# A change to a kernel

A Trainium2 kernel in raw Bass. Each change is traced through the code before it is run; then its result is given, and at the end why.

## The inputs

From the reference program:

~~~python
kernel_name = 'mk_early_fusion_d1_tok_img768_r4_755968'
~~~

The reference program's inputs, by name, type and shape:

~~~text
x: float32 [32, 64, 64, 3]
txt: float32 [32, 32, 192]
L0_tok_W: float32 [768, 192]
L0_tok_b: float32 [192]
L0_tok_pos_emb: float32 [16, 192]
L0_attn_Wq: float32 [192, 192]
L0_attn_bq: float32 [192]
L0_attn_Wk: float32 [192, 192]
L0_attn_bk: float32 [192]
L0_attn_Wv: float32 [192, 192]
L0_attn_bv: float32 [192]
L0_attn_Wo: float32 [192, 192]
L0_attn_bo: float32 [192]
L0_ffn_gate_w: float32 [8, 192]
L0_ffn_w13: float32 [8, 1024, 192]
L0_ffn_w2: float32 [8, 192, 512]
L0_ffn_norm_w: float32 [8, 192]
~~~

## The kernel

This version passes the check below. Parts that the changes do not touch are left out, as marked.

~~~python
from contextlib import ExitStack
import numpy as np
import concourse.bass as bass
from concourse import mybir
F32 = mybir.dt.float32
F32R = mybir.dt.float32r
BF16 = mybir.dt.bfloat16
U32 = mybir.dt.uint32
ALU = mybir.AluOpType
ACT = mybir.ActivationFunctionType
AX = mybir.AxisListType
P = 128
B, IMG, PATCH, CH = 32, 64, 16, 3
NPATCH = (IMG // PATCH) ** 2
PDIM = PATCH * PATCH * CH
PK = PDIM // P
NTXT = 32
S = NPATCH + NTXT
D = 192
D0, D1 = P, D - P
HEADS, HD = 12, 16
N = B * S
HALF = 64
GROUPS = 4
GT = 3
GP = 4
NT = GROUPS * GT
NPAIR = GROUPS * GP
GTOK = GT * P
E, H = 8, 512
MH = H // P
CAP = -(-5 * 2 * N // (4 * E))
CC, CR = 4, CAP // 4
ROW = D + E + 2
W_COL, ID_COL, RMS_COL = D, D + E, D + E + 1
FAR = 1.0e5
LN_EPS, RMS_EPS = 1e-5, 1e-6
assert CAP == 480 and N == 1536 and GTOK == 2 * S * GP
ORDER = [0, 2, 4, 6, 1, 3, 5, 7, 8, 10, 9, 11]
VCOLS = np.concatenate([np.arange(h * HD, (h + 1) * HD) for h in ORDER])
EVEN_ODD = np.concatenate([np.arange(h * HD, (h + 1) * HD) for h in ORDER[0::2] + ORDER[1::2]])
MULTIPLIED = {0: 2, 2: 3, 3: 4, 4: 5, 5: 6, 6: 7, 7: 8, 9: 9, 10: 10, 11: 11}
X_TURNED = {j - 1: t for j, t in MULTIPLIED.items() if t >= GT}
TURNED = {0: 1, **{j + 1: t for j, t in MULTIPLIED.items()}}
PROJECTED = {GP * (t // GT) + t % GT + 3: t for t in range(NT)}
STATISTICS = {1: 1, 4: 2, 7: 3}
ROUTED = {6: 0, 10: 1, 14: 2, 16: 3}
SCATTERED = {7: (0,), 8: (1,), 9: (2,), 11: (3,), 12: (4,), 13: (5,), 15: (6, 7), 16: (8,)}
LATE = 9
HALVED = (E - 1,)
STEPS = [2 * MH if e in HALVED else MH for e in range(E)]
FIRST = [sum(STEPS[:e]) for e in range(E + 1)]
BATCHES = [(0, 1, 2), (3, 4, 5), (6, 7, 8), (9,), (10, 11)]
EXP0, POW0 = 0, E
ONE0, EPS0 = POW0 + 2 * GT, POW0 + 2 * GT + 3
# ... lines 56 to 58 left out
SMALL = SPARE0 + CC
def shape_constants():
# ... lines 61 to 77 left out
    experts = np.tile(np.arange(E, dtype=np.float32), (P, 1))
    small = RMS_EPS / 4
    line = [-0.5] * GT + [0.5] * GT + [1.0, 1.0 + small, 1.0] + [LN_EPS, small * LN_EPS, LN_EPS] + [-1.0] * GT
    power = np.tile(np.array(line, np.float32), (P, 1))
# ... lines 82 to 86 left out
    c["places"] = np.tile(np.arange(CAP, dtype=np.float32), (P, 1))
    return c
def last_tile(j):
    return GT * (j // GP) + min(j % GP, GT - 1)
def pairs_for(t):
    return GP * (t // GT) + t % GT + 2
def part(e, i):
    return slice(i // MH * CAP // 2, (i // MH + 1) * CAP // 2) if e in HALVED else slice(0, CAP)
def build(nc, patches, hinit, posb, tokb, tokw, wqkg, wv, wo, wot, gate, w13, w2, normw,
          rope, mask, small, order, ident, places, out):
    slots = nc.dram_tensor("slots", (E * CAP, ROW), F32, kind="Internal").ap()
    with ExitStack() as ctx:
        def sb(name, shape, dt=F32):
            return ctx.enter_context(nc.sbuf_tensor(name, shape, dt))
        def sem(name):
            return ctx.enter_context(nc.semaphore(name))
# ... lines 103 to 108 left out
        small_sb = sb("small_sb", [P, SMALL])
# ... lines 110 to 137 left out
        zn = blank[0:CR, o0 + 2 * CC * D:o0 + 2 * CC * D + CC * 2 * P].rearrange("p (c d) -> p c d", c=CC)
# ... lines 139 to 143 left out
        zs = keys[0:CR, 0:E * CC * ROW].rearrange("p (e c r) -> p e c r", e=E, c=CC)
        h_all = sb("h_all", [P, NT, D])
# ... lines 146 to 157 left out
        sm = sb("sm", [P, HEADS * S])
        mx = sb("mx", [P, HEADS])
        pr = sb("pr", [P, 2, HEADS, HALF])
        pT = sb("pT", [P, 2, HEADS // 2, P])
        rden = sb("rden", [P, HEADS])
        att = sb("att", [P, 2 * P])
        oT = sb("oT", [P, 2, 2, GTOK])
        st2 = sb("st2", [P, 6])
        mv2 = sb("mv2", [P, GT, 2])
        vp = sb("vp", [P, 2, 3])
        dev2 = sb("dev2", [P, NT, 3])
        rows = sb("rows", [P, NT, ROW])
        first = sb("first", [P, GT])
        late_z = [xn[:, 0, :], xn[:, 1, :], qp[:, 0:2 * P]]
        gx = sb("gx", [P, NT, E])
        lg = sb("lg", [P, NT, E])
        top = sb("top", [P, NT, E])
        choice = sb("choice", [P, NT, E], U32)
        chosen = sb("chosen", [P, GT, 2])
# ... lines 177 to 201 left out
        sc = [ctx.enter_context(nc.psum_tensor(f"scores{i}", [P, 2, 512], F32)) for i in range(2)]
        b4 = ctx.enter_context(nc.psum_tensor("bank4", [P, 512], F32))
        b5 = ctx.enter_context(nc.psum_tensor("bank5", [P, 512], F32))
        b6 = ctx.enter_context(nc.psum_tensor("bank6", [P, 512], F32))
        b7 = ctx.enter_context(nc.psum_tensor("bank7", [P, 512], F32))
        up_bank = [sc[0][:, 0, :], sc[0][:, 1, :], sc[1][:, 0, :], sc[1][:, 1, :]]
        qk_o, attn_o = b4[:, 0:2 * D + E], [b7[:, 0:P], b7[:, P:2 * P]]
        q_o, k_o = sc[1][:, 0, 0:3 * P], sc[1][:, 1, 0:2 * P]
        v_o, x_o = b5[:, 0:D], [b5[:, 0:P], b5[:, P:2 * P]]
        val_o = b6[:, 0:HEADS * (HD + 1)]
        proj_o, gate_o, pos_o = b7[:, 0:D + E], b7[:, 2 * P:3 * P], b6[:, 2 * P:3 * P]
        s_idle = sem("idle_operand_ready")
        s_patch = [sem(f"patches{g}_in") for g in range(GROUPS)]
        s_tokw = sem("tokw_in"); s_posb = sem("posb_in"); s_tokb = sem("tokb_in")
        s_h0 = [sem(f"text{t}_in") for t in range(GT)]; s_h = sem("other_text_in")
        s_ident = sem("ident_in"); s_small = sem("small_in")
        s_wqkg = [sem("wqkg0_in"), sem("wqkg1_in")]
        s_rope = [sem(f"rope_phase{i}_in") for i in range(GT)]
        s_mask = sem("mask_in"); s_order = sem("order_in")
        s_wv = [sem("wv0_in"), sem("wv1_in")]
        s_wo = [sem("wo0_in"), sem("wo1_in")]
# ... lines 223 to 244 left out
        s_vp2 = sem("variance2_ready"); s_pw = sem("rstd2_rms_ready"); s_row = sem("row_ready")
# ... lines 246 to 252 left out
        s_zs = [sem(f"rows_of_expert{e}_in") for e in range(E)]
        s_zn = sem("z_scaled"); s_zt = sem("z_turned"); s_zh = sem("z_high"); s_z = sem("z_ready")
# ... lines 255 to 296 left out
            def load_w13(e):
                at = s_raw[e % 2]
                sp.dma_start(rawa_sb[e % 2], w13[e * D:e * D + P, :]).then_inc(at, 16)
                for lo in (0, D1):
                    sp.dma_start(rawb_sb[e % 2][lo:lo + D1, :], w13[e * D + P:(e + 1) * D, :]).then_inc(at, 16)
            def load_w2(e):
                sp.dma_start(w2_sb[:, e % 2, :, :],
                             w2[e * H:(e + 1) * H, :].rearrange("(m p) d -> p m d", p=P)).then_inc(s_w2[e % 2], 16)
# ... lines 305 to 309 left out
            def residual(lo, hi):
                sp.wait_ge(s_res, hi)
                sp.dma_start(ho[:, lo:hi, :], h_all[:, lo:hi, :]).then_inc(s_h_out, 16)
            residual(0, 6)
            residual(6, 9)
            def gather(e):
                sp.dma_start(zs[:, e, :, :],
                             slots[e * CAP:(e + 1) * CAP, :].rearrange("(c p) r -> p c r", p=CR)).then_inc(s_zs[e], 16)
# ... lines 318 to 332 left out
        def _(pe):
            def stay_warm(n):
                for _ in range(n):
                    pe.matmul(sc[0][:, 0, :], idle_sb[:, 0:P], idle_sb[:, :], start=True, stop=True)
            def patch_product(g, bank):
                for k in range(PK):
                    mm = pe.matmul(bank[:, 0:D], patch_sb[:, k, g * P:(g + 1) * P], tokw_sb[:, k, :],
                                   start=(k == 0), stop=(k == PK - 1))
                mm.then_inc(s_pe_tok, 1)
            def turn_x(t):
                pe.wait_ge(s_xn, t + 1)
                if t >= 1:
                    pe.wait_ge(s_xT, t)
                for n in range(2):
                    mm = pe.transpose(x_o[n], xn[:, t % 2, n * P:(n + 1) * P], ident_sb[:, :])
                mm.then_inc(s_xt, 1)
            def qk_product(t):
                pe.wait_ge(s_xT, t + 1)
                if t >= 1:
                    pe.wait_ge(s_rot, t)
                g, lo = (t // GT) % 2, (t % GT) * P
                pe.matmul(qk_o, xT[:, 0, g, lo:lo + P], wqkg0_sb[:, :], start=True, stop=False)
                pe.matmul(qk_o, xT[0:D1 + 1, 1, g, lo:lo + P], wqkg1_sb[:, :], start=False, stop=True).then_inc(s_qkp, 1)
# ... lines 356 to 368 left out
            def v_product(j):
                pe.wait_ge(s_xT, max([GT] + [t + 1 for i, t in X_TURNED.items() if i <= j]))
                if j >= 1:
                    pe.wait_ge(s_v, 2 * j)
                g, lo = (j // GP) % 2, (j % GP) * 2 * S
                for two in range(2):
                    for n, w in enumerate((wv0_sb, wv1_sb)):
                        for odd in range(2):
                            mm = pe.matmul(v_o[odd * HALF:odd * HALF + S, two * D // 2:(two + 1) * D // 2],
                                           xT[0:(P, D1 + 1)[n], n, g, lo + two * S:lo + (two + 1) * S],
                                           w[:, odd * D // 2:(odd + 1) * D // 2], start=(n == 0), stop=(n == 1))
                mm.then_inc(s_vp, 1)
            def scores(j):
                pe.wait_ge(s_qT, last_tile(j) + 1)
                pe.wait_ge(s_kbd, 4 * (last_tile(j) + 1))
                if j >= 1:
                    pe.wait_ge(s_sh, j)
                bank = sc[0]
                g, at = (j // GP) % 2, (j % GP) * 2 * S
# ... lines 388 to 401 left out
            def turn_probs(j):
                pe.wait_ge(s_exp, j + 1)
                for p in range(HEADS // 2):
                    mm = pe.transpose(sc[1][:, p // 3, (p % 3) * P:(p % 3 + 1) * P],
                                      pr[:, j % 2, 2 * p:2 * p + 2, :].rearrange("p a b -> p (a b)"), ident_sb[:, :])
                    if p % 3 == 2:
                        mm.then_inc(s_pt, 1)
            def values(j):
                pe.wait_ge(s_pT, 2 * (j + 1))
                pe.wait_ge(s_v, 2 * (j + 1))
                if j >= 1:
                    pe.wait_ge(s_att, j)
                if j >= GP + 1:
                    pe.wait_ge(s_posr, 4 if j == NPAIR - 1 else (j - 1) // GP)
                w = 2 * (HD + 1)
                for p in range(HEADS // 2):
                    for two in range(2):
                        lo = two * HALF
                        mm = pe.matmul(val_o[lo:lo + HALF, p * w:(p + 1) * w], pT[:, j % 2, p, lo:lo + HALF],
                                       vbd[:, j % 2, two, p, :, :].rearrange("p a b -> p (a b)"), start=True, stop=True)
                mm.then_inc(s_pv, 1)
            def turn_attention(j):
                pe.wait_ge(s_att, j + 1)
                if j >= 1:
                    pe.wait_ge(s_oT, j)
                for n in range(2):
                    mm = pe.transpose(attn_o[n][:, 0:HALF + S], att[0:HALF + S, n * P:(n + 1) * P], ident_sb[0:HALF + S, 0:HALF + S])
                mm.then_inc(s_ot, 1)
            def project(t):
                pe.wait_ge(s_oT, pairs_for(t))
                if t >= 1:
                    pe.wait_ge(s_lg, t)
                else:
                    pe.wait_ge(s_wogc, 2)
                g, lo = (t // GT) % 2, (t % GT) * P
                pe.matmul(proj_o, oT[:, 0, g, lo:lo + P], wo0_sb[:, :], start=True, stop=False)
                pe.matmul(proj_o, oT[0:D1 + 1, 1, g, lo:lo + P], wo1_sb[:, :], start=False, stop=True).then_inc(s_proj, 1)
            def positions(b, bank):
                pe.wait_ge(s_hots, b + 1)
                if b >= 1:
                    pe.wait_ge(s_posr, b)
                pe.wait_ge(s_att, (5, 9, 13, 15, 16)[b])
                n = len(BATCHES[b])
                at = BATCHES[b][0] % GT
                for i in range(n):
                    for q in range(i):
                        pe.matmul(bank[:, i * E:(i + 1) * E], every_sb[:, :], hots[:, at + q, :], start=(q == 0), stop=False)
                    pe.matmul(bank[:, i * E:(i + 1) * E], before_sb[:, :], hots[:, at + i, :], start=(i == 0), stop=True)
                for q in range(n):
                    mm = pe.matmul(bank[:, n * E:(n + 1) * E], every_sb[:, :], hots[:, at + q, :], start=(q == 0), stop=(q == n - 1))
                mm.then_inc(s_pos, 1)
# ... lines 453 to 482 left out
            for j in range(NPAIR + 2):
# ... lines 484 to 498 left out
                if j >= 2:
                    pe.wait_ge(s_wogc, 2)
                    if any(i < j for i in PROJECTED):
                        pe.wait_ge(s_lg, max(t + 1 for i, t in PROJECTED.items() if i < j))
                    turn_attention(j - 2)
                if j == 0:
# ... lines 505 to 507 left out
                    pe.matmul(gate_o[:, 0:E], mean_sb[:, :], gate_sb[:, 0, :], start=True, stop=False)
                    pe.matmul(gate_o[:, 0:E], mean_sb[0:D1, :], gate_sb[0:D1, 1, :], start=False, stop=True).then_inc(s_gmean, 1)
                if j == 1:
                    for n in range(2):
# ... lines 512 to 519 left out
                    if j >= 1:
                        pe.wait_ge(s_pT, 2 * j)
                    turn_qk(TURNED[j])
                if j in PROJECTED:
                    project(PROJECTED[j])
                if j in X_TURNED:
                    pe.wait_ge(s_v, 2 * j)
                    turn_x(X_TURNED[j])
                if j in ROUTED:
                    positions(ROUTED[j], pos_o)
            def turn(e):
                pe.wait_ge(s_zn, e + 1)
                if e >= 1:
                    pe.wait_ge(s_z, 2 * e)
                for n, bank in enumerate((b4, b5)):
                    for c in range(CC):
                        mm = pe.transpose(bank[:, c * CR:(c + 1) * CR], zn[:, c, n * P:(n + 1) * P],
                                          ident_sb[0:CR, 0:CR])
                    mm.then_inc(s_zt, 1)
# ... lines 539 to 557 left out
            def down(e, c, parts):
                par = e % 2
                o = (b6, b7)[c // 2][0:CR, (c % 2) * D:(c % 2 + 1) * D]
                if e == E - 1:
                    o = (b6, b7, b4, b5)[c][0:CR, 0:D]
                if c < 2 and parts[0] == 0:
                    pe.wait_ge(s_w2[par], 16 * (e // 2 + 1))
                if len(parts) == MH and e in HALVED:
                    pe.wait_ge(s_hT, FIRST[e] + MH)
                for m in parts:
                    mm = pe.matmul(o, hT[:, m, c * CR:(c + 1) * CR], w2_sb[:, par, m, :], start=(m == 0), stop=(m == MH - 1))
                return mm
            def expert(e):
# ... lines 571 to 588 left out
                if e not in HALVED:
                    if e >= 1:
                        pe.wait_ge(s_yw, CC * (e - 1) + 2)
                    down(e, 0, (0, 1, 2))
                    if e >= 1:
                        pe.wait_ge(s_yw, CC * e)
                    down(e, 2, (0, 1, 2))
                    pe.wait_ge(s_hT, FIRST[e + 1])
# ... lines 597 to 602 left out
                elif e + 1 < E:
                    pe.wait_ge(s_yw, CC * e)
                    down(e, 2, (0, 1, 2))
                    pe.wait_ge(s_hT, FIRST[e + 1])
# ... lines 607 to 614 left out
            def late_product(t):
                pe.wait_ge(s_latez, t - LATE + 1)
                pe.wait_ge(s_onehot, t - LATE + 1)
                for n, bank in enumerate((b4, b5)):
                    mm = pe.matmul(bank[:, 0:CAP], late_z[t - LATE][:, n * P:(n + 1) * P], late_hot[:, t - LATE, :],
                                   start=(t == LATE), stop=(t == NT - 1))
                    if t == NT - 1:
                        mm.then_inc(s_zt, 1)
            stay_warm(2)
            pe.wait_ge(s_v, 2 * NPAIR)
            late_product(9)
            stay_warm(6)
            positions(4, pos_o)
            stay_warm(4)
            late_product(10)
            pe.wait_ge(s_zn, 1)
            for n, bank in enumerate((b4, b5)):
                for c in range(CC):
                    pe.matmul(bank[:, c * CR:(c + 1) * CR], zn[:, c, n * P:(n + 1) * P], ident_sb[0:CR, 0:CR],
                              start=False, stop=False)
            late_product(11)
            for e in range(E):
                expert(e)
        @block.scalar
        def _(act):
            act.dma_start(h_all[:, 0, :], hinit[:, 0, :]).then_inc(s_h0[0], 16)
            act.dma_start(posb_sb[:, :], posb).then_inc(s_posb, 16)
            act.dma_start(tokb_sb[:, :], tokb).then_inc(s_tokb, 16)
            act.dma_start(ident_sb[:, :], ident).then_inc(s_ident, 16)
            act.dma_start(small_sb[:, :], small).then_inc(s_small, 16)
            act.dma_start(mask_sb[:, :], mask).then_inc(s_mask, 16)
            for t in range(1, GT):
                act.dma_start(h_all[:, t, :], hinit[:, t, :]).then_inc(s_h0[t], 16)
            act.dma_start(gate_sb[:, 0, :], gate[0:P, :]).then_inc(s_gatew[0], 16)
            act.dma_start(gate_sb[0:D1, 1, :], gate[P:D, :]).then_inc(s_gatew[1], 16)
            act.dma_start(orderf_sb[:, :], order).then_inc(s_order, 16)
            def copy_x(t):
                g, lo = (t // GT) % 2, (t % GT) * P
                act.wait_ge(s_xt, t + 1)
                act.copy(xT[:, :, g, lo:lo + P], b5[:, 0:2 * P].rearrange("p (n k) -> p n k", n=2)).then_inc(s_xT, 1)
            def copy_q(t):
                g, lo = (t // GT) % 2, (t % GT) * P
                act.wait_ge(s_qt, t + 1)
                act.copy(qT[:, g, :, lo:lo + P], q_o.rearrange("p (n k) -> p n k", n=3)).then_inc(s_qT, 1)
            def copy_k(t):
                g, lo = (t // GT) % 2, (t % GT) * P
                act.wait_ge(s_kt, t + 1)
                for n in range(4):
                    act.copy(kbd[32 * n:32 * n + 32, g, :, n, lo:lo + P],
                             k_o[32 * n:32 * n + 32, :].rearrange("p (b k) -> p b k", b=2)).then_inc(s_kbd, 1)
            def copy_v(j):
                act.wait_ge(s_vp, j + 1)
                if j >= 2:
                    act.wait_ge(s_pv, j - 1)
                for odd in range(2):
                    lo = odd * HALF
                    act.copy(vbd[lo:lo + S, j % 2, :, :, odd, 0:HD],
                             v_o[lo:lo + S, :].rearrange("p (a b d) -> p a b d", a=2, d=HD)).then_inc(s_v, 1)
            def exponent(j):
                act.wait_ge(s_sh, j + 1)
                if j >= 2:
                    act.wait_ge(s_pt, 2 * (j - 1))
                act.activation(pr[:, j % 2, :, 0:S], sm[:, :].rearrange("p (h k) -> p h k", k=S), ACT.Exp,
                               scale=HD ** -0.5).then_inc(s_exp, 1)
            def copy_probs(j):
                if j >= 2:
                    act.wait_ge(s_pv, j - 1)
                for r in range(2):
                    act.wait_ge(s_pt, 2 * j + r + 1)
                    act.copy(pT[:, j % 2, 3 * r:3 * r + 3, :].rearrange("p a b -> p (a b)"),
                             sc[1][:, r, 0:3 * P]).then_inc(s_pT, 1)
            def copy_attention(j):
                g, lo = (j // GP) % 2, (j % GP) * 2 * S
                act.wait_ge(s_ot, j + 1)
                act.copy(oT[:, :, g, lo:lo + 2 * S].rearrange("p n (a b) -> p n a b", a=2),
                         b7[:, 0:2 * P].rearrange("p (n a b) -> p n a b", n=2, a=2)[:, :, :, 0:S]).then_inc(s_oT, 1)
            def weight(b):
                n, at = len(BATCHES[b]), BATCHES[b][0] % GT
                act.wait_ge(s_gap, b + 1)
                act.activation(ratio[:, at:at + n], gapd[:, at:at + n], ACT.Exp).then_inc(s_ratio, 1)
            def split_high(e, n):
                par = e % 2
                if n == 0:
                    act.wait_ge(s_raw[par], 48 * (e // 2 + 1))
                if e >= 2 and n == 0:
                    act.wait_ge(s_up, FIRST[e - 1])
                act.copy((wah, wbh)[n][:, par, :], (rawa_sb, rawb_sb)[n][par]).then_inc(s_wh, 1)
# ... lines 702 to 707 left out
            for j in range(NPAIR + 2):
# ... lines 709 to 718 left out
                    for n, w in enumerate((P, D1 + 1)):
                        act.wait_ge(s_wo[n], 16)
                        act.wait_ge(s_wog, 1)
                        act.copy((wo0_sb, wo1_sb)[n][:, D:D + E], gate_o[0:w, n * E:(n + 1) * E]).then_inc(s_wogc, 1)
                if j in X_TURNED:
                    copy_x(X_TURNED[j])
                if j in TURNED:
                    copy_k(TURNED[j])
                    copy_q(TURNED[j])
                if j in ROUTED:
                    weight(ROUTED[j])
                if 12 <= j < 16:
                    split_high(*divmod(j - 12, 2))
                if j == NPAIR + 1:
                    weight(4)
            def prepare(e):
                par = e % 2
                act.wait_ge(s_zt, 2 * e + 1)
                if e >= 2:
                    act.wait_ge(s_up, FIRST[e - 1])
                act.mul(z0h[:, par, :], b4[:, 0:CAP], nw0_sb[:, e:e + 1]).then_inc(s_zh, 1)
                act.wait_ge(s_zt, 2 * e + 2)
                act.mul(z1[:, par, :], b5[:, 0:CAP], nw1_sb[:, e:e + 1]).then_inc(s_zh, 1)
            def weigh_x(e):
                act.wait_ge(s_zs[e], 16 if e else 32)
                if e >= 2:
                    act.wait_ge(s_add, 64 * (e - 1))
                for c in range(CC):
                    ins = act.mul(yw[e % 2][:, c, :], zs[:, e, c, 0:D], zs[:, e, c, W_COL + e:W_COL + e + 1])
                ins.then_inc(s_xw, 1)
            for n in range(3):
                act.wait_ge(s_nw[n], 16)
            prepare(0)
            for e in range(E):
                for i in range(STEPS[e]):
                    some = part(e, i)
                    act.wait_ge(s_up, FIRST[e] + i + 1)
                    if e >= 1 or i >= 2:
                        act.wait_ge(s_hT, FIRST[e] + i - 1)
                    act.activation(sg[:, i % 2, some], up_bank[2 * (i % 2)][:, some], ACT.Silu).then_inc(s_silu, 1)
                    if 1 <= e < E - 1 and i < 2:
                        split_high(e + 1, i)
# ... lines 761 to 765 left out
        def _(dve):
# ... lines 767 to 788 left out
            def patch_tokens(g, bank):
                dve.wait_ge(s_pe_tok, g + 1)
                dve.tensor_tensor(ptok_sb[:, g, :], bank[:, 0:D], posb_sb[:, :], ALU.add).then_inc(s_ptok, 1)
# ... lines 792 to 806 left out
            def norm1(t):
                if t >= 2:
                    dve.wait_ge(s_xt, t - 1)
                if t >= GT:
                    dve.wait_ge(s_rstd1, GT + t // GT)
                dve.tensor_scalar(xn[:, t % 2, 0:D], h_all[:, t, :], mv[:, t:t + 1, 0], dev1[:, 0, t:t + 1],
                                  ALU.subtract, ALU.mult).then_inc(s_xn, 1)
            def rotate(t):
                i = t % GT
                dve.wait_ge(s_qkp, t + 1)
                if t < GT:
                    dve.wait_ge(s_rope[i], 16)
                if t >= 1:
                    dve.wait_ge(s_k, t)
                    dve.wait_ge(s_q, t)
                dve.tensor_scalar(gx[:, t, :], qk_o[:, 2 * D:2 * D + E], dev1[:, 1, t:t + 1], None, ALU.mult)
                q2 = qk_o[:, 0:2 * D]
                cos = rope_sb[:, i, 0, :].unsqueeze(1).to_broadcast([P, 2, D])
                dve.tensor_tensor(rc[:, :].rearrange("p (a d) -> p a d", a=2), q2.rearrange("p (a d) -> p a d", a=2),
                                  cos, ALU.mult)
                pairs = q2.rearrange("p (a n two) -> p a n two", a=2, two=2)
                rs4 = rs[:, :].rearrange("p (a n two) -> p a n two", a=2, two=2)
                sin = rope_sb[:, i, 1, :].rearrange("p (n two) -> p n two", two=2)
                for k in range(2):
                    ins = dve.tensor_tensor(rs4[:, :, :, k], pairs[:, :, :, 1 - k],
                                            sin[:, :, k].unsqueeze(1).to_broadcast([P, 2, D // 2]), ALU.mult)
                ins.then_inc(s_rot, 1)
            def shift(j):
                dve.wait_ge(s_sc, j + 1)
                if j >= 1:
                    dve.wait_ge(s_exp, j)
                both = sc[0][:, :, :].rearrange("p a c -> p (a c)")
                three = both[:, 0:768].rearrange("p (g c) -> p g c", c=256)[:, :, 0:4 * S]
                four = three.rearrange("p g (h k) -> p g h k", k=S)
                dve.tensor_reduce(mx[:, :].rearrange("p (g h) -> p g h", g=3), four, AX.X, ALU.max).then_inc(s_mx, 1)
                dve.wait_ge(s_mx, j + 1)
                dve.tensor_tensor(sm[:, :].rearrange("p (g h k) -> p g h k", g=3, k=S), four,
                                  mx[:, :].rearrange("p (g h) -> p g h", g=3).unsqueeze(3).to_broadcast([P, 3, 4, S]),
                                  ALU.subtract).then_inc(s_sh, 1)
            def divide(j):
                dve.wait_ge(s_pv, j + 1)
                o4 = val_o.rearrange("p (h d) -> p h d", h=HEADS)
                dve.reciprocal(rden[:, :], o4[:, :, HD]).then_inc(s_den, 1)
                dve.wait_ge(s_den, j + 1)
                if j >= 1:
                    dve.wait_ge(s_ot, j)
                dve.tensor_tensor(att[:, 0:D].rearrange("p (h d) -> p h d", h=HEADS), o4[:, :, 0:HD],
                                  rden[:, :].unsqueeze(2).to_broadcast([P, HEADS, HD]),
                                  ALU.mult).then_inc(s_att, 1)
            steps = [0]
            def link(ins):
                steps[0] += 1
                ins.then_inc(sC, 1)
                dve.wait_ge(sC, steps[0])
            def residual(t):
                dve.wait_ge(s_proj, t + 1)
                ht = h_all[:, t, :]
                dve.tensor_tensor(ht, proj_o[:, 0:D], ht, ALU.add).then_inc(s_res, 1)
                dve.tensor_tensor(lg[:, t, :], proj_o[:, D:D + E], gx[:, t, :], ALU.add).then_inc(s_lg, 1)
                dve.wait_ge(s_res, t + 1)
                link(dve.bn_stats(st2[:, :], ht))
                link(dve.bn_aggr(mv2[:, t % GT, :], st2[:, :]))
                dve.scalar_tensor_tensor(vp[:, t % 2, :], small_sb[:, ONE0:ONE0 + 3], mv2[:, t % GT, 1:2],
                                         small_sb[:, EPS0:EPS0 + 3], ALU.mult, ALU.add).then_inc(s_vp2, 1)
                dve.wait_ge(s_lg, t + 1)
                dve.max(top[:, t, :], lg[:, t, :]).then_inc(s_top, 1)
                dve.wait_ge(s_top, t + 1)
                dve.max_index(choice[:, t, :], top[:, t, :], lg[:, t, :]).then_inc(s_choice, 1)
            def norm2(t):
                dve.wait_ge(s_pw, t + 1)
                dve.tensor_scalar(rows[:, t, 0:D], h_all[:, t, :], mv2[:, t % GT, 0:1], dev2[:, t, 0:1],
                                  ALU.subtract, ALU.mult).then_inc(s_row, 1)
            def late_rows(t):
                dve.wait_ge(s_pw, t + 1)
                z, mean, scale = late_z[t - LATE], mv2[:, t % GT, 0:1], dev2[:, t, 1:2]
                dve.tensor_scalar(z[:, 0:P], h_all[:, t, 0:P], mean, scale, ALU.subtract, ALU.mult)
                dve.tensor_scalar(z[:, P:2 * P].rearrange("p (two d) -> p two d", two=2),
                                  h_all[:, t, P:D].unsqueeze(1).to_broadcast([P, 2, D1]), mean, scale,
                                  ALU.subtract, ALU.mult).then_inc(s_latez, 1)
            def route(b):
                tiles = BATCHES[b]
                n, lo, hi = len(tiles), tiles[0], tiles[-1] + 1
                some = slice(lo % GT, lo % GT + n)
                if b >= 1:
                    dve.wait_ge(s_slot, min(b, 3))
                    dve.wait_ge(s_weights, min(b, 3))
                dve.wait_ge(s_choice, hi)
                link(dve.tensor_copy(chosen[:, some, :], choice[:, lo:hi, 0:2]))
                ex = small_sb[:, EXP0:EXP0 + E].unsqueeze(1).to_broadcast([P, 2 * n, E])
                link(dve.tensor_tensor(hot[:, some, :, :].rearrange("p a b e -> p (a b) e"), ex,
                                       chosen[:, some, :].rearrange("p a b -> p (a b)").unsqueeze(2).to_broadcast([P, 2 * n, E]),
                                       ALU.is_equal))
                dve.tensor_tensor(hots[:, some, :], hot[:, some, 0, :], hot[:, some, 1, :], ALU.add).then_inc(s_hots, 1)
            def gap(b):
                tiles = BATCHES[b]
                n, lo, hi = len(tiles), tiles[0], tiles[-1] + 1
                some = slice(lo % GT, lo % GT + n)
                link(dve.tensor_tensor(gapd[:, some], top[:, lo:hi, 1], top[:, lo:hi, 0], ALU.subtract))
                dve.wait_ge(s_pw, hi)
                dve.tensor_tensor(gapd[:, some], gapd[:, some], dev2[:, lo:hi, 0], ALU.mult).then_inc(s_gap, 1)
            def assign(b, bank):
                tiles = BATCHES[b]
                n, lo, hi = len(tiles), tiles[0], tiles[-1] + 1
                some = slice(lo % GT, lo % GT + n)
                dve.wait_ge(s_pos, b + 1)
                link(dve.tensor_tensor(pos[:, 0:n, :], bank[:, 0:n * E].rearrange("p (a e) -> p a e", e=E),
                                       count[:, :].unsqueeze(1).to_broadcast([P, n, E]), ALU.add))
                dve.tensor_tensor(count[:, :], bank[:, n * E:(n + 1) * E], count[:, :], ALU.add).then_inc(s_posr, 1)
                link(dve.tensor_tensor(posk[:, 0:n, :, :], hot[:, some, :, :],
                                       pos[:, 0:n, :].unsqueeze(2).to_broadcast([P, n, 2, E]), ALU.mult))
                link(dve.tensor_reduce(pk[:, 0:2 * n], posk[:, 0:n, :, :].rearrange("p a b e -> p (a b) e"), AX.X, ALU.add))
                dve.scalar_tensor_tensor(base[:, 0:2 * n], chosen[:, some, :].rearrange("p a b -> p (a b)"), float(CAP),
                                         pk[:, 0:2 * n], ALU.mult, ALU.add)
                link(dve.tensor_scalar(over[:, 0:2 * n], pk[:, 0:2 * n], float(CAP), FAR, ALU.is_ge, ALU.mult))
                dve.tensor_tensor(slot[:, 2 * lo:2 * hi], over[:, 0:2 * n], base[:, 0:2 * n], ALU.add).then_inc(s_slot, 1)
                if lo >= LATE:
                    dve.wait_ge(s_places, 16)
                    dve.wait_ge(s_slot, b + 1)
                    link(dve.tensor_reduce(first[:, some], slot[:, 2 * lo:2 * hi].rearrange("p (a k) -> p a k", k=2), AX.X, ALU.min))
                    for t in tiles:
                        i = t - LATE
                        dve.tensor_scalar(late_hot[:, i, :], places_sb, first[:, i:i + 1], None, ALU.is_equal).then_inc(s_onehot, 1)
            def split_rest(e, n):
                par = e % 2
                dve.wait_ge(s_wh, 2 * e + n + 1)
                if n == 0:
                    dve.tensor_tensor(wal[:, par, :], rawa_sb[par], wah[:, par, :].bitcast(F32), ALU.subtract).then_inc(s_wl, 1)
                else:
                    dve.tensor_tensor(wbl[:, par, :], rawb_sb[par], wbh[:, par, :].bitcast(F32), ALU.subtract).then_inc(s_wl, 1)
            def scale(e):
                dve.wait_ge(s_zs[e], 16)
                if e >= 1:
                    dve.wait_ge(s_zt, 2 * e)
                if e >= 1:
                    dve.tensor_copy(tok[:, e, :], zs[:, e, :, ID_COL]).then_inc(s_tok, 1)
                rms = zs[:, e, :, RMS_COL:RMS_COL + 1]
                dve.tensor_tensor(zn[:, :, 0:D], zs[:, e, :, 0:D], rms.to_broadcast([CR, CC, D]), ALU.mult)
                dve.tensor_tensor(zn[:, :, D:2 * P], zs[:, e, :, D0:D], rms.to_broadcast([CR, CC, D1]),
                                  ALU.mult).then_inc(s_zn, 1)
            patch_tokens(0, b7)
            for t in range(GT):
# ... lines 948 to 966 left out
            for j in range(NPAIR + 2):
# ... lines 968 to 971 left out
                if j < NPAIR:
                    shift(j)
                if j == 0:
                    dve.wait_ge(s_gmean, 1)
                    for n in range(2):
                        w = (P, D1)[n]
                        dve.tensor_tensor(gatec_sb[0:w, n, :], gate_sb[0:w, n, :], gate_o[0:w, 0:E], ALU.subtract).then_inc(s_gatec, 1)
                    dve.wait_ge(s_order, 16)
                    dve.tensor_copy(before_sb[:, :], orderf_sb[:, :])
                if j - 2 in PROJECTED:
                    norm2(PROJECTED[j - 2])
                if j in ROUTED:
                    route(ROUTED[j])
                    gap(ROUTED[j])
                if j in STATISTICS:
                    g = STATISTICS[j]
                    if g == 1:
                        dve.wait_ge(s_ptok_in, 16 * (GTOK // S))
                    statistics(range(GT * g, GT * (g + 1)), GT + g - 1)
                if j in X_TURNED:
                    norm1(X_TURNED[j])
                if j in MULTIPLIED:
                    rotate(MULTIPLIED[j])
                if j in ROUTED:
                    assign(ROUTED[j], pos_o)
                if 13 <= j < 17:
                    split_rest(*divmod(j - 13, 2))
                if j == NPAIR:
                    late_rows(9)
            late_rows(10)
            residual(11)
            route(4)
            scale(0)
            late_rows(11)
            assign(4, pos_o)
            gap(4)
            norm2(10)
            norm2(11)
            def z_rest(e):
                par = e % 2
                dve.wait_ge(s_zh, 2 * e + 1)
                dve.scalar_tensor_tensor(z0l[:, par, :], b4[:, 0:CAP], nw0_sb[:, e:e + 1],
                                         z0h[:, par, :].bitcast(F32), ALU.mult, ALU.subtract).then_inc(s_z, 1)
                dve.wait_ge(s_zh, 2 * e + 2)
                low = z1[D1:P, par, :]
                dve.scalar_tensor_tensor(low, b5[D1:P, 0:CAP], nw1_sb[D1:P, e:e + 1],
                                         low.bitcast(F32), ALU.mult, ALU.subtract).then_inc(s_z, 1)
            def weigh(e, c):
                o = (b6, b7)[c // 2][0:CR, (c % 2) * D:(c % 2 + 1) * D]
                if e == E - 1:
                    o = (b6, b7, b4, b5)[c][0:CR, 0:D]
                    dve.wait_ge(s_down, 2 * e + c + 1)
                elif c % 2 == 0:
                    dve.wait_ge(s_down, 2 * e + c // 2 + 1)
                dve.scalar_tensor_tensor(yw[e % 2][:, c, :], o, zs[:, e, c, W_COL + e:W_COL + e + 1], yw[e % 2][:, c, :],
                                         ALU.mult, ALU.add).then_inc(s_yw, 1)
            z_rest(0)
            for e in range(E):
                more = e + 1 < E
                for i in range(STEPS[e]):
# ... lines 1032 to 1035 left out
                    dve.tensor_tensor(hT[:, i % MH, some], sg[:, i % 2, some], up_bank[2 * (i % 2) + 1][:, some],
                                      ALU.mult).then_inc(s_hT, 1)
                    if more and i == (0 if e else MH - 1):
                        scale(e + 1)
# ... lines 1040 to 1047 left out
                if e == 0:
                    dve.wait_ge(s_zs[0], 32)
                    dve.tensor_copy(tok[:, e, :], zs[:, e, :, ID_COL]).then_inc(s_tok, 1)
                dve.wait_ge(s_xw, e + 1)
                for c in range(2 if e in HALVED else 0, CC):
                    weigh(e, c)
        @block.gpsimd
        def _(pool):
            pool.memset(keys[:, 0:4 * 4 * GTOK], 0.0).then_inc(s_kzero, 1)
            def rstd(tiles, n):
                lo, hi = tiles[0], tiles[-1] + 1
                pool.wait_ge(s_var1, n + 1)
                pool.tensor_tensor(dev1[:, :, lo:hi], ve1[:, :, lo:hi],
                                   small_sb[:, POW0:POW0 + 2 * GT].rearrange("p (a b) -> p a b", a=2)[:, :, 0:hi - lo],
                                   ALU.pow).then_inc(s_rstd1, 1)
            def rotated(t):
                pool.wait_ge(s_rot, t + 1)
                if t >= 1:
                    pool.wait_ge(s_kt, t)
                pool.tensor_tensor(kk[:, 0:D], rc[:, D:2 * D], rs[:, D:2 * D], ALU.add)
                pool.tensor_tensor(kk[:, D:2 * P], rc[:, D + D0:2 * D], rs[:, D + D0:2 * D], ALU.add).then_inc(s_k, 1)
                if t >= 1:
                    pool.wait_ge(s_qt, t)
                def four(x):
                    return x[:, 0:P].rearrange("p (j par d) -> p par j d", par=2, d=HD)
                def two(x):
                    return x[:, P:D].rearrange("p (j par d) -> p par j d", par=2, d=HD)
                pool.tensor_tensor(qp[:, 0:288].rearrange("p (par x) -> p par x", x=144)[:, :, 0:P].rearrange(
                    "p par (j x) -> p par j x", x=32)[:, :, :, 0:HD], four(rc), four(rs), ALU.add)
                pool.tensor_tensor(qp[:, 256:416].rearrange("p (par x) -> p par x", x=80)[:, :, 0:64].rearrange(
                    "p par (j x) -> p par j x", x=32)[:, :, :, 0:HD], two(rc), two(rs), ALU.add).then_inc(s_q, 1)
            def power2(t):
                pool.wait_ge(s_vp2, t + 1)
                pool.tensor_tensor(dev2[:, t, :], vp[:, t % 2, :], small_sb[:, POW0 + GT - 2:POW0 + GT + 1],
                                   ALU.pow).then_inc(s_pw, 1)
                pool.wait_ge(s_pw, t + 1)
                pool.tensor_tensor(rows[:, t, RMS_COL:RMS_COL + 1], dev2[:, t, 1:2], dev2[:, t, 2:3], ALU.mult).then_inc(s_rms, 1)
            def weights(b):
                tiles = BATCHES[b]
                n, lo, hi = len(tiles), tiles[0], tiles[-1] + 1
                some = slice(lo % GT, lo % GT + n)
                pool.wait_ge(s_hots, b + 1)
                pool.wait_ge(s_ratio, b + 1)
                pool.tensor_scalar(total[:, some], ratio[:, some], 1.0, None, ALU.add).then_inc(s_share, 1)
                pool.wait_ge(s_share, 4 * b + 1)
                pool.tensor_tensor(wts[:, some, 0], total[:, some], small_sb[:, NEG0:NEG0 + n], ALU.pow).then_inc(s_share, 1)
                pool.wait_ge(s_share, 4 * b + 2)
                pool.tensor_tensor(wts[:, some, 1], wts[:, some, 0], ratio[:, some], ALU.mult).then_inc(s_share, 1)
                pool.wait_ge(s_share, 4 * b + 3)
                pool.tensor_tensor(wk[:, some, :, :], hot[:, some, :, :],
                                   wts[:, some, :].unsqueeze(3).to_broadcast([P, n, 2, E]), ALU.mult).then_inc(s_share, 1)
                pool.wait_ge(s_share, 4 * b + 4)
                pool.tensor_tensor(rows[:, lo:hi, W_COL:W_COL + E], wk[:, some, 0, :], wk[:, some, 1, :],
                                   ALU.add).then_inc(s_weights, 1)
            def scatter(t):
                pool.wait_ge(s_slot, [t in tiles for tiles in BATCHES].index(True) + 1)
                pool.wait_ge(s_weights, [t in tiles for tiles in BATCHES].index(True) + 1)
                pool.wait_ge(s_rms, t + 1)
                pool.wait_ge(s_row, t + 1)
                for k in range(2):
                    pool.indirect_dma_start(
                        out=slots, out_offset=bass.IndirectOffsetOnAxis(ap=slot[:, 2 * t + k:2 * t + k + 1], axis=0),
                        in_=rows[:, t, :], in_offset=None,
                        bounds_check=E * CAP - 1, oob_is_err=False).then_inc(s_late if t >= LATE else s_disp, 16)
            pool.wait_ge(s_small, 16)
            pool.memset(zero_sb, 0.0).then_inc(s_zeroed, 1)
            pool.wait_ge(s_zeroed, 1)
            pool.tensor_copy(zero_sb[:, :, ID_COL], small_sb[0:CR, SPARE0:SPARE0 + CC]).then_inc(s_zero, 1)
            for t in range(GT):
                rstd((t,), t)
            pool.tensor_copy(rows[:, :, ID_COL], small_sb[:, IDS0:IDS0 + NT]).then_inc(s_ids, 1)
            rotated(0)
            rotated(1)
            pool.wait_ge(s_ids, 1)
            for j in range(NPAIR + 2):
                if j == GP:
                    pool.wait_ge(s_cleared, 16)
                for t in SCATTERED.get(j, ()):
                    scatter(t)
                if j - 1 in PROJECTED:
                    power2(PROJECTED[j - 1])
                if j in STATISTICS:
                    g = STATISTICS[j]
                    rstd(range(GT * g, GT * (g + 1)), GT + g - 1)
                if j in MULTIPLIED:
                    rotated(MULTIPLIED[j])
                if j in ROUTED:
                    weights(ROUTED[j])
            power2(11)
            weights(4)
            pool.wait_ge(s_zs[0], 16)
            for t in range(LATE, NT):
                scatter(t)
            pool.wait_ge(s_h_out, 64)
            for e in range(E):
                pool.wait_ge(s_tok, e + 1 if e >= 2 else 2)
                if e >= 1:
                    pool.wait_ge(s_add, 64 * e)
                for c in range(CC):
                    pool.wait_ge(s_yw, CC * e + c + 1)
                    pool.indirect_dma_start(
                        out=out, out_offset=bass.IndirectOffsetOnAxis(ap=tok[:, e, c:c + 1], axis=0),
# ... lines 1150 to 1152 left out
_INS = ["patches", "hinit", "posb", "tokb", "tokw", "wqkg", "wv", "wo", "wot", "gate", "w13", "w2", "normw",
        "rope", "mask", "small", "order", "ident", "places"]
def kernel(x, txt, L0_tok_W, L0_tok_b, L0_tok_pos_emb, L0_attn_Wq, L0_attn_bq, L0_attn_Wk, L0_attn_bk,
# ... lines 1156 to 1164 left out
    arrays = {
        "patches": flat.transpose(1, 0, 2),
        "hinit": hinit.reshape(NT, P, D).transpose(1, 0, 2),
        "posb": np.tile(a["L0_tok_pos_emb"], (P // NPATCH, 1)),
        "tokb": np.tile(a["L0_tok_b"][None, :], (P, 1)),
# ... lines 1170 to 1184 left out
    for name in _INS:
        arr = np.ascontiguousarray(arrays[name])
        feeds[f"in_{name}"] = arr
        args.append(nc.dram_tensor(f"in_{name}", arr.shape, mybir.dt.from_np(arr.dtype), kind="ExternalInput").ap())
    args.append(nc.dram_tensor("out_rows", (N + CAP, D), F32, kind="ExternalOutput").ap())
# ... lines 1190 to 1193 left out
~~~

## The check

Each version is built for the chip and then run in the instruction-level simulator with its race detector on. The run must end, and the outputs must be finite and agree with the reference within bounds. A version can fail by a data race, a semaphore race, a deadlock, NaN or inf, wrong values, a read of memory that it has not written, or a refusal by the build. The simulator fills memory that was never written with NaN and refuses most reads of bytes that still belong to an earlier tile. The race detector takes semaphore waits and drains, with what follows from them, as order. Queue order serves between TensorE's matmuls and transposes, except in the row-tile case below; on another engine it does not order a compute instruction's write after an earlier compute instruction's read, whatever the distance. It also counts as data races, when nothing orders them, two engines on one PSUM bank and 32-partition quadrant, reads included; two matmuls from different row tiles of one tiling mode into one bank and quadrant; and two Pool instructions in which different Q7 cores both read or both write the same 16 partitions, the cores being counted from each operand's start partition. A wait on an engine's compute instruction covers its earlier compute instructions. Most reads of SBUF or PSUM bytes last written under another tensor's name are refused, padding included.

## Change 1, to the kernel above

~~~diff
--- before.py
+++ after.py
@@ -164,7 +164,7 @@
         oT = sb("oT", [P, 2, 2, GTOK])
         st2 = sb("st2", [P, 6])
         mv2 = sb("mv2", [P, GT, 2])
-        vp = sb("vp", [P, 2, 3])
+        vp = sb("vp", [P, NT, 3])
         dev2 = sb("dev2", [P, NT, 3])
         rows = sb("rows", [P, NT, ROW])
         first = sb("first", [P, GT])
@@ -210,6 +210,7 @@
         v_o, x_o = b5[:, 0:D], [b5[:, 0:P], b5[:, P:2 * P]]
         val_o = b6[:, 0:HEADS * (HD + 1)]
         proj_o, gate_o, pos_o = b7[:, 0:D + E], b7[:, 2 * P:3 * P], b6[:, 2 * P:3 * P]
+        late_pos = sc[0][:, 1, 0:P]
         s_idle = sem("idle_operand_ready")
         s_patch = [sem(f"patches{g}_in") for g in range(GROUPS)]
         s_tokw = sem("tokw_in"); s_posb = sem("posb_in"); s_tokb = sem("tokb_in")
@@ -412,7 +413,7 @@
                 if j >= 1:
                     pe.wait_ge(s_att, j)
                 if j >= GP + 1:
-                    pe.wait_ge(s_posr, 4 if j == NPAIR - 1 else (j - 1) // GP)
+                    pe.wait_ge(s_posr, (j - 1) // GP)
                 w = 2 * (HD + 1)
                 for p in range(HEADS // 2):
                     for two in range(2):
@@ -440,7 +441,10 @@
                 pe.wait_ge(s_hots, b + 1)
                 if b >= 1:
                     pe.wait_ge(s_posr, b)
-                pe.wait_ge(s_att, (5, 9, 13, 15, 16)[b])
+                if b < 3:
+                    pe.wait_ge(s_att, GP * b + 5)
+                else:
+                    pe.wait_ge(s_sh, NPAIR)
                 n = len(BATCHES[b])
                 at = BATCHES[b][0] % GT
                 for i in range(n):
@@ -526,7 +530,7 @@
                     pe.wait_ge(s_v, 2 * j)
                     turn_x(X_TURNED[j])
                 if j in ROUTED:
-                    positions(ROUTED[j], pos_o)
+                    positions(ROUTED[j], pos_o if j < NPAIR else late_pos)
             def turn(e):
                 pe.wait_ge(s_zn, e + 1)
                 if e >= 1:
@@ -624,7 +628,7 @@
             pe.wait_ge(s_v, 2 * NPAIR)
             late_product(9)
             stay_warm(6)
-            positions(4, pos_o)
+            positions(4, late_pos)
             stay_warm(4)
             late_product(10)
             pe.wait_ge(s_zn, 1)
@@ -725,12 +729,10 @@
                 if j in TURNED:
                     copy_k(TURNED[j])
                     copy_q(TURNED[j])
-                if j in ROUTED:
+                if j in ROUTED and j < NPAIR:
                     weight(ROUTED[j])
-                if 12 <= j < 16:
-                    split_high(*divmod(j - 12, 2))
-                if j == NPAIR + 1:
-                    weight(4)
+                if 11 <= j < 15:
+                    split_high(*divmod(j - 11, 2))
             def prepare(e):
                 par = e % 2
                 act.wait_ge(s_zt, 2 * e + 1)
@@ -748,6 +750,14 @@
                 ins.then_inc(s_xw, 1)
             for n in range(3):
                 act.wait_ge(s_nw[n], 16)
+            act.wait_ge(s_zs[0], 16)
+            for c in range(CC):
+                rms = zs[:, 0, c, RMS_COL:RMS_COL + 1]
+                act.mul(zn[:, c, 0:D], zs[:, 0, c, 0:D], rms)
+                ins = act.mul(zn[:, c, D:2 * P], zs[:, 0, c, D0:D], rms)
+            ins.then_inc(s_zn, 1)
+            weight(3)
+            weight(4)
             prepare(0)
             for e in range(E):
                 for i in range(STEPS[e]):
@@ -866,7 +876,7 @@
                 dve.wait_ge(s_res, t + 1)
                 link(dve.bn_stats(st2[:, :], ht))
                 link(dve.bn_aggr(mv2[:, t % GT, :], st2[:, :]))
-                dve.scalar_tensor_tensor(vp[:, t % 2, :], small_sb[:, ONE0:ONE0 + 3], mv2[:, t % GT, 1:2],
+                dve.scalar_tensor_tensor(vp[:, t, :], small_sb[:, ONE0:ONE0 + 3], mv2[:, t % GT, 1:2],
                                          small_sb[:, EPS0:EPS0 + 3], ALU.mult, ALU.add).then_inc(s_vp2, 1)
                 dve.wait_ge(s_lg, t + 1)
                 dve.max(top[:, t, :], lg[:, t, :]).then_inc(s_top, 1)
@@ -978,11 +988,12 @@
                         dve.tensor_tensor(gatec_sb[0:w, n, :], gate_sb[0:w, n, :], gate_o[0:w, 0:E], ALU.subtract).then_inc(s_gatec, 1)
                     dve.wait_ge(s_order, 16)
                     dve.tensor_copy(before_sb[:, :], orderf_sb[:, :])
-                if j - 2 in PROJECTED:
+                if j - 2 in PROJECTED and j <= NPAIR:
                     norm2(PROJECTED[j - 2])
                 if j in ROUTED:
                     route(ROUTED[j])
-                    gap(ROUTED[j])
+                    if j < NPAIR:
+                        gap(ROUTED[j])
                 if j in STATISTICS:
                     g = STATISTICS[j]
                     if g == 1:
@@ -992,19 +1003,18 @@
                     norm1(X_TURNED[j])
                 if j in MULTIPLIED:
                     rotate(MULTIPLIED[j])
-                if j in ROUTED:
+                if j in ROUTED and j < NPAIR:
                     assign(ROUTED[j], pos_o)
-                if 13 <= j < 17:
-                    split_rest(*divmod(j - 13, 2))
-                if j == NPAIR:
-                    late_rows(9)
-            late_rows(10)
+                if 12 <= j < 16:
+                    split_rest(*divmod(j - 12, 2))
+            assign(3, late_pos)
             residual(11)
             route(4)
-            scale(0)
             late_rows(11)
-            assign(4, pos_o)
+            assign(4, late_pos)
+            gap(3)
             gap(4)
+            norm2(9)
             norm2(10)
             norm2(11)
             def z_rest(e):
@@ -1078,10 +1088,16 @@
                     "p par (j x) -> p par j x", x=32)[:, :, :, 0:HD], two(rc), two(rs), ALU.add).then_inc(s_q, 1)
             def power2(t):
                 pool.wait_ge(s_vp2, t + 1)
-                pool.tensor_tensor(dev2[:, t, :], vp[:, t % 2, :], small_sb[:, POW0 + GT - 2:POW0 + GT + 1],
+                pool.tensor_tensor(dev2[:, t, :], vp[:, t, :], small_sb[:, POW0 + GT - 2:POW0 + GT + 1],
                                    ALU.pow).then_inc(s_pw, 1)
                 pool.wait_ge(s_pw, t + 1)
                 pool.tensor_tensor(rows[:, t, RMS_COL:RMS_COL + 1], dev2[:, t, 1:2], dev2[:, t, 2:3], ALU.mult).then_inc(s_rms, 1)
+            def late_rows(t):
+                z, mean, scale = late_z[t - LATE], mv2[:, t % GT, 0:1], dev2[:, t, 1:2]
+                pool.tensor_scalar(z[:, 0:P], h_all[:, t, 0:P], mean, scale, ALU.subtract, ALU.mult)
+                pool.tensor_scalar(z[:, P:2 * P].rearrange("p (two d) -> p two d", two=2),
+                                  h_all[:, t, P:D].unsqueeze(1).to_broadcast([P, 2, D1]), mean, scale,
+                                  ALU.subtract, ALU.mult).then_inc(s_latez, 1)
             def weights(b):
                 tiles = BATCHES[b]
                 n, lo, hi = len(tiles), tiles[0], tiles[-1] + 1
@@ -1131,9 +1147,13 @@
                     rstd(range(GT * g, GT * (g + 1)), GT + g - 1)
                 if j in MULTIPLIED:
                     rotated(MULTIPLIED[j])
-                if j in ROUTED:
+                if j in ROUTED and j < NPAIR:
                     weights(ROUTED[j])
+                if j == NPAIR:
+                    late_rows(9)
+            late_rows(10)
             power2(11)
+            weights(3)
             weights(4)
             pool.wait_ge(s_zs[0], 16)
             for t in range(LATE, NT):
~~~

### Trace

1. The diff in order.
 - `vp` grows from `[P, 2, 3]` to `[P, NT, 3]`, 120 bytes per partition; its writer and reader index `t`.
 - `late_pos = sc[0][:, 1, 0:P]`, a new view of the second bank of `scores0`.
 - `values(15)` waits for `s_posr` 3, not 4.
 - `positions(b)` waits for `s_att` `GP*b+5` if b<3, else `s_sh` 16; batches 3 and 4 go to `late_pos`.
 - ACT: `weight(3)`, `weight(4)` move after the loop; `split_high` runs at j=11..14; ACT writes `zn` for expert 0 and increments `s_zn`.
 - DVE: `scale(0)`, `late_rows(9)`, `late_rows(10)` go; `assign(3)`, `gap(3)`, `norm2(9)` move after the loop; `split_rest` runs one j earlier.
 - Pool: gains `late_rows(9)` and `late_rows(10)`; `weights(3)` moves after `power2(11)`.

2. `vp`. DVE writes `vp[:, t, :]` with `s_vp2`, and Pool reads it after `s_vp2` t+1. Each of the 12 slots is written once, so the dropped `s_pw` waits that protected reuse are no longer needed for it.

3. `values` and bank 6. `ROUTED` gives PE `positions(0..2)` at j=6, 10, 14. The waits 5, 9, 13 equal the old tuple. `values(5)`, `(9)`, `(13)` still wait for `s_posr` 1, 2, 3. Batches 3 and 4 no longer touch `b6`, so `values(15)` needs only (15-1)//4 = 3, which covers the last DVE read of `pos_o`. That wait is enough.

4. Can `late_pos` meet other users of that bank? The last score reader is `shift(15)`, whose second read increments `s_sh` to 16; `wait_ge(s_sh, NPAIR)` covers both its reads. `stay_warm` writes `sc[0][:, 0, :]`, another bank. `positions(4)` waits for `s_posr` 4, incremented by the second PSUM read of `assign(3)`, the first being linked before it. The groups within each call are issued one after another, so `start` clears no unfinished group. By the Trainium skill's PSUM page `first_mm` clears only bits, so finished columns keep their data.

5. Could expert 0 overwrite `late_pos` (`up_bank[1]`) while `assign(4)` reads it? Part of `expert` is left out. An up product needs `z0h`, written by `prepare(0)`. ACT runs that after `weight(4)`, which waits for `s_gap` 5; `gap(4)` follows `assign(4)` on DVE and covers it. A product fed by `z0h` therefore comes after the reads.

6. Pool `late_rows(9)`. It has no wait of its own; is its input ready? `PROJECTED` has t=9 at 15, so Pool runs `power2(9)` at j=16, before `late_rows(9)` in the same trip. `power2` waits for `s_vp2` 10, covering `h_all[:, 9]` and `mv2[:, 0]`, then waits for `s_pw` 10 after writing `dev2`. `late_rows(10)` likewise follows `power2(10)` at j=17 and its `s_pw` 11. No later residual rewrites `mv2[:, 0]` or `mv2[:, 1]`. The operands are SBUF, all from partition 0, with two pointer scalars both F32; the cores keep their own partitions.

7. The output bytes are `xn[:, 0]` and `xn[:, 1]`, formerly written here by DVE. Are the old reads over? The last `turn_x(11)` comes at PE j=10. `qk_product(11)` waits for `s_xT` 12, DVE `rotate(11)` waits for `s_qkp` 12, and Pool `rotated(11)` at j=11 waits for `s_rot` 12. This chain puts both `norm1` writes and the PE reads before Pool's trip 16.

8. `s_latez` now has two incrementing engines. Can DVE's `late_rows(11)` supply count 1 or 2? It first waits for `s_pw` 12, incremented by `power2(11)`, which Pool issues after `late_rows(10)`. That wait covers Pool's earlier instructions, so counts 1, 2, 3 are fixed.

9. ACT `zn`. Shapes: `zn[:, c, 0:D]` is [120,192]; `zn[:, c, D:2P]` is [120,64] from `zs` columns 128..191; `rms` is [120,1]. All 256 columns of each c are written, as in `scale`. ACT waits for `s_zs[0]` 16, the first gather. PE waits for `s_zn` 1, and the last ACT instruction carries it. `scale(1)` rewrites `zn` only after `s_zt` 2, which `late_product(11)` posts after PE passed the `s_zn` wait; so DVE's second increment cannot satisfy the first wait either.

10. The second gather of expert 0 rewrites `zs[:, 0]`. Formerly DVE order through `s_row` protected the read in `scale(0)`; is ACT's read protected? The muls precede `weight(3)`, which increments `s_ratio` to 4. Pool `weights(3)` waits for that, and `scatter(9)` waits for `s_weights` 4. A gather of the late rows must follow those scatters for its data; the SP lines doing it are left out. The late increment to 32 therefore follows the ACT read.

11. Any earlier tenants of the `zn` bytes in `blank` would be in omitted declarations. `s_zs[0]` 16 is a late point: it comes after the early rows have been scattered, and `scatter(8)` is at Pool j=16. No printed later use of `blank` under another view conflicts, so nothing printed breaks this.

12. Routing buffers. `route(3)` uses slot 0 and `route(4)` slots 1 and 2 of `hot`, `hots`, `chosen`, `gapd`, `ratio`, so delayed `gap(3)`, `weight(3)` and `weights(3)` still find batch 3. `route(4)` waits for `s_weights` min(4,3)=3, not 4. For slot reuse against batch 2 that 3 suffices. `assign(3)` ends with waits on `s_slot` 4 and a link, so `assign(4)` may reuse `pos`, `posk`, `pk`, `base`, `over`. `s_share` runs on from 12 to 16 and 20.

13. Deadlock, run forwards. DVE j=16: `route(3)` raises `s_hots` to 4. PE j=16: `positions(3)`. DVE j=17 reaches `residual(10)` before `assign(3)`, so PE `project(11)` gets `s_lg` 11. Pool reaches `power2(11)` without `weights(3)`, giving `s_pw` 12. PE takes `s_onehot` 1, then `positions(4)` with `s_hots` 5 and `s_posr` 4, before it waits for `s_zn` 1. DVE then does `assign(4)`, `gap(3)`, `gap(4)`; ACT does `weight(3)`, `weight(4)`; Pool does `weights(3)`, `weights(4)`. `norm2(9)`, `(10)`, `(11)` give `s_row` 10 to 12. No cycle appears.

14. `split_high` at j=11..14 makes the same four calls in order, and `split_rest` at 12..15 waits for `s_wh`. Does the earlier write to `wah` touch live bytes, or is its `s_raw` 48 late? The storage of `wah`/`rawa_sb` and the SP lines calling `load_w13` are left out; the printed part has only the body of `load_w13` and the wait on the loads. This remains the residual doubt.

15. Forecast. Every printed race candidate closes: the riskiest new access, ACT reading `zs[:, 0]` before the late gather, is closed by `pool.wait_ge(s_ratio, b + 1)` ahead of the scatters; the PSUM move is closed by `pe.wait_ge(s_sh, NPAIR)`. The remaining risk is a data race or hang behind the earlier weight split in lines left out. A pass is expected.

Verdict before the run: it passes the check (chance of passing: 80 in 100).

### Result

The version passed the check.

## Why change 1 passed

A near version failed with a data race:

~~~text
RaceCondition: Single-core race (core 0)
WRITE(vp) without proper synchronization with prior op READ(vp) which is Pool instruction #115, but this WRITE is only synchronized with Pool instructions through #108.
Prior Instruction I-3868 :  PL TensorTensor wait:S[variance2_ready]>=10 out=[dt.float32@dev2_set+27:[[36, 128], [1, 3]]] in=[dt.float32@vp_set+3:[[6, 128], [1, 3]], dt.float32@small_sb_set+9:[[39, 128], [1, 3]]] op=AluOpType.pow  update:S[rstd2_rms_ready]++1
[cut]
~~~

From that version to this one:

~~~diff
--- before.py
+++ after.py
@@ -165,5 +165,5 @@
         st2 = sb("st2", [P, 6])
         mv2 = sb("mv2", [P, GT, 2])
-        vp = sb("vp", [P, 2, 3])
+        vp = sb("vp", [P, NT, 3])
         dev2 = sb("dev2", [P, NT, 3])
         rows = sb("rows", [P, NT, ROW])
@@ -877,5 +877,5 @@
                 link(dve.bn_stats(st2[:, :], ht))
                 link(dve.bn_aggr(mv2[:, t % GT, :], st2[:, :]))
-                dve.scalar_tensor_tensor(vp[:, t % 2, :], small_sb[:, ONE0:ONE0 + 3], mv2[:, t % GT, 1:2],
+                dve.scalar_tensor_tensor(vp[:, t, :], small_sb[:, ONE0:ONE0 + 3], mv2[:, t % GT, 1:2],
                                          small_sb[:, EPS0:EPS0 + 3], ALU.mult, ALU.add).then_inc(s_vp2, 1)
                 dve.wait_ge(s_lg, t + 1)
@@ -1089,5 +1089,5 @@
             def power2(t):
                 pool.wait_ge(s_vp2, t + 1)
-                pool.tensor_tensor(dev2[:, t, :], vp[:, t % 2, :], small_sb[:, POW0 + GT - 2:POW0 + GT + 1],
+                pool.tensor_tensor(dev2[:, t, :], vp[:, t, :], small_sb[:, POW0 + GT - 2:POW0 + GT + 1],
                                    ALU.pow).then_inc(s_pw, 1)
                 pool.wait_ge(s_pw, t + 1)
~~~

The change takes from DVE every wait on `s_pw` that stood between `power2(9)` and `residual(11)`. In the passing kernel `gap(3)`, `norm2(9)` and DVE's `late_rows(9)` each waited for `s_pw` 10, and `late_rows(10)` for 11. Now `norm2(8)` at j=15 is the last such wait before `residual(11)`, and it covers only `s_pw` 9.

With `vp[:, t % 2, :]`, tiles 9 and 11 share slot 1. The near version's message names I-3868: its wait `variance2_ready` >= 10, its input at `vp_set+3` and its output at `dev2_set+27` (9 x 3) make it `power2(9)` reading slot 1. The writer is not named, but the only printed writer of `vp` is the `scalar_tensor_tensor` of `residual`, and after tile 9 only `residual(11)` writes slot 1. That write is ordered only through Pool #108, while the read is #115.

The message's rule decides: a write needs synchronization with a prior read by another engine. `vp = sb("vp", [P, NT, 3])` with `vp[:, t, :]` on both sides gives each of 12 tiles its own 3 values, so no slot is rewritten and no wait is owed. The remaining order, write before read, is `pool.wait_ge(s_vp2, t + 1)`. A chip was not run; the Trainium skill's overview calls unsynced concurrent access to one memory a real hazard.

The trace in hindsight. The forecast was right. Step 2 decided it: 12 slots each written once make the dropped `s_pw` waits unnecessary for `vp`, which the near version's message confirms from the other side. Step 2 did not name `residual(11)` against `power2(9)` as the pair those waits had guarded. The step 13 order of `residual(10)` before `assign(3)` rests on left-out DVE loop lines. Step 10's late gather, step 11's `blank` tenants and step 14's weight loads also rest on left-out lines; the pass settles these doubts for the simulator only.

To carry over. When work carrying a wait is moved to another engine or later in the queue, list the double-buffered operands whose reuse that wait also protected, here `vp[:, t % 2, :]`, and check the last wait left before each overwrite.
